# A change to a kernel

A Trainium2 kernel in raw Bass. Each change is traced through the code before it is run; then its result is given, and at the end why.

## The inputs

From the reference program:

~~~python
kernel_name = 'mk_adaln_ffn_d1_seqx_r8_919c57'
~~~

The reference program's inputs, by name, type and shape:

~~~text
x: float32 [16, 128, 128]
fside_Bx1x1024x16_0: float32 [16, 1, 128, 16]
cond_1024: float32 [16, 128]
L0_cond_W: float32 [128, 128]
L0_cond_fc_bias: float32 [128]
L0_ffn_gate_w: float32 [16, 128]
L0_ffn_up_w: float32 [16, 512, 128]
L0_ffn_up_b: float32 [16, 512]
L0_ffn_gw: float32 [16, 512, 128]
L0_ffn_gb: float32 [16, 512]
L0_ffn_down_w: float32 [16, 128, 512]
L0_ffn_down_b: float32 [16, 128]
L0_ffn_sh_gate_w: float32 [256, 128]
L0_ffn_sh_up_w: float32 [256, 128]
L0_ffn_sh_down_w: float32 [128, 256]
~~~

## The kernel

This version passes the check below.

~~~python
from contextlib import ExitStack
import concourse.bass as bass
from concourse import mybir
ALU = mybir.AluOpType
ACT = mybir.ActivationFunctionType
AX_X = mybir.AxisListType.X
F32 = mybir.dt.float32
BF16 = mybir.dt.bfloat16
I32 = mybir.dt.int32
P = 128
B = 16
T = B * P
R = 16
E = 16
CAP = T * 2 // E
CT = CAP // P
F = 512
FC = F // P
SH = 256
SC = SH // P
K = P // E
CH = T // K
HB = CH // P
ROW = P + E
UPPER = [4.0 ** (6 - n) for n in range(7)]
LOWER = [4.0 ** (7 - n) / 65536 for n in range(8)]
STEPS = len(UPPER) + len(LOWER)
C_WT, C_COND, C_FCB = 0, 128, 144
C_FIRST = C_FCB + 1
C_GATE, C_ID, C_J, C_UNIT = C_FIRST, C_FIRST + 240, C_FIRST + 368, C_FIRST + 369
C_NEXT = C_UNIT + 3 * STEPS
C_N = C_NEXT + 3 * STEPS
WARM = 8
IN_STEPS, OUT_STEPS = range(0, 14), range(2, STEPS)
SLOTS = B - len(OUT_STEPS)
GATE_AT = P - E
B_ONES, B_HALF, B_LOW, B_IOTA = 0, P, 2 * P, 3 * P
B_BLK = B_IOTA + P * B
B_N = B_BLK + E * B
S_G, S_U, S_D = 0, SH, 2 * SH
S_N = 3 * SH
G_G, G_U, G_GB, G_UB = 0, F, 2 * F, 2 * F + FC
G_N = 2 * F + 2 * FC
def moe_program(nc, xT, fsT, cf, cb, shw, wgu, wd, down_b, out):
    ctx = ExitStack()
    with ctx:
        def sb(name, shape, dt=F32):
            return ctx.enter_context(nc.sbuf_tensor(name, shape, dt))
        def sem(name):
            return ctx.enter_context(nc.semaphore(name))
        table = nc.dram_tensor("h_and_scores", (T, ROW), F32, kind="Internal").ap()
        xT_sb = sb("xT_sb", [P, B, P])
        fsT_sb = sb("fsT_sb", [R, B, P])
        cf_sb = sb("cf_sb", [P, C_N])
        cb_sb = sb("cb_sb", [P, B_N], BF16)
        sh_sb = sb("sh_sb", [P, S_N])
        db_sb = sb("db_sb", [P, E, P])
        wgu_sb = [sb(f"wgu{i}", [P, G_N]) for i in range(2)]
        wd_sb = [sb(f"wd{i}", [P, FC, P]) for i in range(2)]
        biasT = sb("biasT", [P, B])
        weff = sb("weff", [P, B, P])
        hT = sb("hT", [P, T])
        hrow = sb("hrow", [P, B, ROW])
        score = sb("score", [P, CH])
        cand = sb("cand", [P, 3])
        place = sb("place", [P, 1])
        place4 = sb("place4", [P, 1])
        passed = sb("passed", [P, 3])
        coarse = sb("coarse", [P, CH], mybir.dt.uint16)
        fine = sb("fine", [P, CH])
        signs = sb("signs", [P, CH])
        low_half = sb("low_half", [P, CH])
        hits = sb("hits", [P, 2, CH], BF16)
        cnt = sb("cnt", [P, 3], BF16)
        warm = sb("warm", [P, P], BF16)
        spare = sb("spare", [P, 2])
        rank_cnt = sb("rank_cnt", [P, 3], BF16)
        above = sb("above", [P, CH])
        equal = sb("equal", [P, CH])
        zeros = sb("zeros", [P, CH])
        ranks = sb("ranks", [P, 2, CH])
        slot = sb("slot", [P, CH])
        second = sb("second", [P, E, B])
        row_of = sb("row_of", [P, E, B], BF16)
        parts = sb("parts", [P, 2, E, B], BF16)
        sh_silu = [sb(f"sh_silu{i}", [P, SH]) for i in range(2)]
        sh_up = [sb(f"sh_up{i}", [P, SH]) for i in range(2)]
        sh_act = [sb(f"sh_act{i}", [P, SH]) for i in range(2)]
        first = sb("first", [P, B, P])
        onehot = [sb(f"onehot{i}", [P, P, B], BF16) for i in range(2)]
        parts_of = [sb(f"parts_of{i}", [P, CT, 4, B], BF16) for i in range(2)]
        idx_all = sb("idx_all", [P, E, CT], I32)
        idx_g = [sb(f"idx_g{i}", [P, CT], I32) for i in range(2)]
        idx_s = [sb(f"idx_s{i}", [P, CT], I32) for i in range(2)]
        rows = [sb(f"rows{i}", [P, CT, ROW]) for i in range(2)]
        weight = sb("weight", [P, E, CT])
        xinT = [sb(f"xinT{i}", [P, CAP]) for i in range(2)]
        silu = sb("silu", [P, FC, CAP])
        act_sb = [sb(f"act{i}", [P, FC, CAP]) for i in range(2)]
        y_raw = sb("y_raw", [P, CT, P])
        y_sb = [sb(f"y{i}", [P, CT, P]) for i in range(2)]
        bank = [ctx.enter_context(nc.psum_tensor(f"bank{i}", [P, 512], F32)) for i in range(8)]
        WT = cf_sb[:, C_WT:C_WT + P]
        ident = cf_sb[:, C_ID:C_ID + P]
        token = cf_sb[:, C_J:C_J + 1]
        ones = cb_sb[:, B_ONES:B_ONES + P]
        half = cb_sb[:, B_HALF:B_HALF + P]
        halves = score[:].bitcast(mybir.dt.uint16).rearrange("p (c two) -> p c two", two=2)
        lower = cb_sb[:, B_LOW:B_LOW + P]
        iota = cb_sb[:, B_IOTA:B_IOTA + P * B].rearrange("p (m b) -> p m b", b=B)
        block_at = cb_sb[:, B_BLK:B_BLK + E * B].rearrange("p (e b) -> p e b", b=B)
        ld_fs, ld_wt, ld_cf, ld_cb, warm_ready = (
            sem("ld_fs"), sem("ld_wt"), sem("ld_cf"), sem("ld_cb"), sem("warm_ready"))
        ld_x = [sem(f"ld_x{g}") for g in range(4)]
        ld_sh, ld_db = sem("ld_sh"), sem("ld_db")
        ld_wgu = [sem(f"ld_wgu{i}") for i in range(2)]
        ld_wd = [sem(f"ld_wd{i}") for i in range(2)]
        bias_ready, lowrank_ready, weff_ready = sem("bias_ready"), sem("lowrank_ready"), sem("weff_ready")
        y_ready, h_ready, hrow_T, hrow_ready = sem("y_ready"), sem("h_ready"), sem("hrow_T"), sem("hrow_ready")
        logits_ready, score_ready, scoreT, hscore_ready = (
            sem("logits_ready"), sem("score_ready"), sem("scoreT"), sem("hscore_ready"))
        counted, counted_act, summed, cand_ready, fine_ready, low_ready, coarse_ready = (
            sem("counted"), sem("counted_act"), sem("summed"), sem("cand_ready"), sem("fine_ready"), sem("low_ready"),
            sem("coarse_ready"))
        sh_gu, sh_up_ready, sh_act_ready, sh_down, first_ready = (
            sem("sh_gu"), sem("sh_up_ready"), sem("sh_act_ready"), sem("sh_down"), sem("first_ready"))
        rank_counted, offs_ready, slot_ready, slotT, chain = (
            sem("rank_counted"), sem("offs_ready"), sem("slot_ready"), sem("slotT"), sem("chain"))
        parts_ready, pool_turn, second_ready = sem("parts_ready"), sem("pool_turn"), sem("second_ready")
        table_done = [sem(f"table_done{i}") for i in range(2)]
        first_done = [sem(f"first_done{i}") for i in range(2)]
        onehot_ready, idx_summed, idx_ready = sem("onehot_ready"), sem("idx_summed"), sem("idx_ready")
        gathered = [sem(f"gathered{i}") for i in range(2)]
        scattered = [sem(f"scattered{i}") for i in range(2)]
        xin_T, xin_ready = sem("xin_T"), sem("xin_ready")
        gu_ready, silu_ready, act_ready = sem("gu_ready"), sem("silu_ready"), sem("act_ready")
        down_ready, y_read, y_done = sem("down_ready"), sem("y_read"), sem("y_done")
        def loads(s, e):
            return e // 2 * s + s
        UNROLL = 4
        TURNS = (E - 4) // UNROLL
        sh_bank = [bank[1], bank[7]]
        def shared_behind(n, finish, start):
            if n in OUT_STEPS:
                finish(OUT_STEPS.index(n))
            if n in IN_STEPS:
                start(IN_STEPS.index(n))
        def shared_slot(n, finish, start):
            if len(OUT_STEPS) + n < B:
                finish(len(OUT_STEPS) + n)
            if len(IN_STEPS) + n < B:
                start(len(IN_STEPS) + n)
        block = ctx.enter_context(nc.Block())
        @block.sync
        def _(sp):
            sp.dma_start(fsT_sb[:], fsT).then_inc(ld_fs, 16)
            for g in range(4):
                sp.dma_start(xT_sb[:, 4 * g:4 * g + 4, :], xT[:, 4 * g:4 * g + 4, :]).then_inc(ld_x[g], 16)
            sp.dma_start(cf_sb[:, C_FIRST:], cf[:, C_FIRST:]).then_inc(ld_cf, 16)
            sp.dma_start(cb_sb[:], cb).then_inc(ld_cb, 16)
            sp.dma_start(sh_sb[:], shw).then_inc(ld_sh, 16)
            for e in range(2):
                sp.dma_start(wgu_sb[e][:], wgu[e]).then_inc(ld_wgu[e], 16)
                sp.dma_start(wd_sb[e][:], wd[e]).then_inc(ld_wd[e], 16)
            sp.dma_start(db_sb[:], down_b.partition_broadcast(P)).then_inc(ld_db, 16)
            sp.wait_ge(hrow_ready, 4)
            sp.wait_ge(hscore_ready, 1)
            trows = table.rearrange("(b p) c -> p b c", p=P)
            for n in range(2):
                sp.dma_start(trows[:, 8 * n:8 * n + 8, :], hrow[:, 8 * n:8 * n + 8, :]).then_inc(table_done[n], 16)
            orows = out.rearrange("b p c -> p b c")
            for n in range(2):
                sp.wait_ge(first_ready, 8 * n + 8)
                sp.dma_start(orows[:, 8 * n:8 * n + 8, :], first[:, 8 * n:8 * n + 8, :]).then_inc(first_done[n], 16)
            def load_gu(e, p):
                sp.wait_ge(act_ready, e * FC - FC)
                sp.dma_start(wgu_sb[p][:], wgu[bass.ds(e, 1)].rearrange("o p c -> (o p) c")).then_inc(ld_wgu[p], 16)
            def load_d(e, p):
                sp.wait_ge(down_ready, e - 1)
                sp.dma_start(wd_sb[p][:], wd[bass.ds(e, 1)].rearrange("o p c d -> (o p) c d")).then_inc(ld_wd[p], 16)
            with sp.Fori(0, (E - 2) // 2) as i:
                for u in range(2):
                    load_gu(i * 2 + (2 + u), u)
                    load_d(i * 2 + (2 + u), u)
            for s in scattered:
                sp.wait_ge(s, 16 * CT * E // 2)
        @block.tensor
        def _(pe):
            def keep_warm(n, to=bank[7]):
                for _ in range(n):
                    pe.matmul(to[:, :], nc.const_aps.tensor(1.0, [P, P], BF16),
                              nc.const_aps.tensor(1.0, [P, 512], BF16), start=True, stop=True)
            keep_warm(WARM)
            def low_rank(g):
                for n in range(4):
                    f = fsT_sb[:, 4 * g + n, :]
                    mm = pe.matmul(bank[g][:, n * P:(n + 1) * P], f, f, start=True, stop=True)
                mm.then_inc(lowrank_ready, 1)
                keep_warm(1)
            def project(g):
                pe.wait_ge(weff_ready, g + 1)
                pe.wait_ge(ld_x[g], 16)
                for n in range(4):
                    mm = pe.matmul(bank[4 + g][:, n * P:(n + 1) * P], weff[:, 4 * g + n, :],
                                   xT_sb[:, 4 * g + n, :], start=True, stop=True)
                mm.then_inc(y_ready, 1)
            def logits(g):
                for k in range(g * 4 // HB, (g + 1) * 4 // HB):
                    pe.wait_ge(h_ready, max(HB * (k + 1), 4))
                    at = C_GATE + GATE_AT - E * k
                    mm = pe.matmul(bank[4][:, 0:CH], cf_sb[:, at:at + P], hT[:, k * CH:(k + 1) * CH],
                                   start=(k == 0), stop=(k == K - 1))
                if g == 3:
                    mm.then_inc(logits_ready, 1)
            def h_rows(g):
                for b in range(4 * g, 4 * g + 4):
                    tr = pe.transpose(bank[g][:, b % 4 * P:(b % 4 + 1) * P], hT[:, b * P:(b + 1) * P], ident)
                tr.then_inc(hrow_T, 1)
            pe.wait_ge(ld_fs, 16)
            low_rank(0)
            low_rank(1)
            project(0)
            low_rank(2)
            project(1)
            low_rank(3)
            project(2)
            pe.wait_ge(ld_cf, 16)
            logits(0)
            project(3)
            h_rows(0)
            logits(1)
            h_rows(1)
            logits(2)
            logits(3)
            h_rows(2)
            h_rows(3)
            def shared_in(t):
                if t > 1:
                    pe.wait_ge(sh_up_ready, t - 1)
                for c in range(2 * SC):
                    mm = pe.matmul(sh_bank[t % 2][:, c * P:(c + 1) * P], sh_sb[:, c * P:(c + 1) * P],
                                   hT[:, t * P:(t + 1) * P], start=True, stop=True)
                mm.then_inc(sh_gu, 1)
            def shared_out(t):
                if t:
                    pe.wait_ge(first_ready, t)
                pe.matmul(bank[2][:, 0:P], xT_sb[:, t, :], ident, start=True, stop=False)
                pe.wait_ge(sh_act_ready, t + 1)
                for c in range(SC):
                    mm = pe.matmul(bank[2][:, 0:P], sh_act[t % 2][:, c * P:(c + 1) * P],
                                   sh_sb[:, S_D + c * P:S_D + (c + 1) * P], start=False, stop=(c == SC - 1))
                mm.then_inc(sh_down, 1)
            def sum_counts(n):
                pe.wait_ge(counted, n + 1)
                pe.matmul(bank[0][:, 0:2], ones, cnt[:, 0:2], start=True, stop=True)
                pe.wait_ge(counted_act, n + 1)
                pe.matmul(bank[0][:, 2:3], half, cnt[:, 2:3], start=True, stop=True).then_inc(summed, 1)
            pe.wait_ge(ld_cb, 16)
            pe.wait_ge(ld_sh, 16)
            pe.wait_ge(hrow_ready, 3)
            keep_warm(4)
            pe.wait_ge(score_ready, 1)
            for h in range(HB):
                tr = pe.transpose(bank[5][:, h * P:(h + 1) * P], score[:, h * P:(h + 1) * P], ident)
            tr.then_inc(scoreT, 1)
            keep_warm(5)
            for n in range(STEPS):
                sum_counts(n)
                shared_behind(n, shared_out, shared_in)
            slot_n = iter(range(SLOTS))
            def shared_next():
                shared_slot(next(slot_n), shared_out, shared_in)
            pe.wait_ge(rank_counted, 1)
            pe.matmul(bank[0][:, 8:10], lower, rank_cnt[:, 1:3], start=True, stop=False)
            pe.matmul(bank[0][:, 8:10], ones, rank_cnt[:, 0:2], start=False, stop=True).then_inc(offs_ready, 1)
            shared_next()
            pe.wait_ge(slot_ready, 1)
            for h in range(HB):
                tr = pe.transpose(bank[3][:, h * P:(h + 1) * P], slot[:, h * P:(h + 1) * P], ident)
            tr.then_inc(slotT, 1)
            keep_warm(6, bank[6])
            def sum_indices(e, p, ahead):
                pe.wait_ge(onehot_ready, e + 1)
                if ahead:
                    pe.wait_ge(idx_ready, e)
                for b in range(B):
                    mm = pe.matmul(bank[0][:, 0:4 * CT], onehot[p][:, :, b],
                                   parts_of[p][:, :, :, b].rearrange("p n q -> p (n q)"),
                                   start=(b == 0), stop=(b == B - 1))
                mm.then_inc(idx_summed, 1)
            def transpose_rows(e, p, ahead):
                pe.wait_ge(gathered[p], loads(16 * CT, e))
                if ahead:
                    pe.wait_ge(xin_ready, e)
                for c in range(CT):
                    tr = pe.transpose(bank[3][:, c * P:(c + 1) * P], rows[p][:, c, 0:P], ident)
                tr.then_inc(xin_T, 1)
            def gate_up(e, p, ahead):
                pe.wait_ge(xin_ready, e + 1)
                pe.wait_ge(ld_wgu[p], loads(16, e))
                for f in range(FC):
                    if ahead:
                        pe.wait_ge(act_ready, e * FC + (f + 1 - FC))
                    pe.matmul(bank[4 + f][:, 0:CAP], wgu_sb[p][:, G_G + f * P:G_G + (f + 1) * P], xinT[p][:],
                              start=True, stop=True)
                    pe.matmul(bank[4 + f][:, CAP:2 * CAP], wgu_sb[p][:, G_U + f * P:G_U + (f + 1) * P],
                              xinT[p][:], start=True, stop=True).then_inc(gu_ready, 1)
            def down(e, p, ahead):
                pe.wait_ge(act_ready, e * FC + FC)
                pe.wait_ge(ld_wd[p], loads(16, e))
                if ahead:
                    pe.wait_ge(y_read, e)
                for c in range(CT):
                    for f in range(FC):
                        mm = pe.matmul(bank[2][:, c * P:(c + 1) * P], act_sb[p][:, f, c * P:(c + 1) * P],
                                       wd_sb[p][:, f, :], start=(f == 0), stop=(f == FC - 1))
                mm.then_inc(down_ready, 1)
            def expert(e, p):
                transpose_rows(e + 1, 1 - p, True)
                gate_up(e, p, True)
                sum_indices(e + 3, 1 - p, True)
                down(e - 1, 1 - p, True)
            sum_indices(0, 0, False)
            shared_next()
            keep_warm(2, bank[6])
            sum_indices(1, 1, True)
            shared_next()
            keep_warm(4, bank[6])
            sum_indices(2, 0, True)
            keep_warm(4, bank[6])
            transpose_rows(0, 0, False)
            pe.wait_ge(sh_up_ready, B)
            gate_up(0, 0, False)
            transpose_rows(1, 1, True)
            sum_indices(3, 1, True)
            pe.wait_ge(first_ready, B)
            with pe.Fori(0, TURNS) as i:
                for u in range(UNROLL):
                    expert(i * UNROLL + (1 + u), (1 + u) % 2)
            for e in range(E - 3, E):
                if e + 1 < E:
                    transpose_rows(e + 1, 1 - e % 2, True)
                gate_up(e, e % 2, True)
                down(e - 1, 1 - e % 2, True)
            down(E - 1, 1, True)
        @block.scalar
        def _(act):
            act.dma_start(cf_sb[:, 0:C_FIRST], cf[:, 0:C_FIRST]).then_inc(ld_wt, 16)
            act.wait_ge(warm_ready, 1)
            act.activation(spare[:, 0:1], warm[:, 0:1], ACT.Gelu)
            act.wait_ge(bias_ready, 1)
            for b in range(B):
                if b % 4 == 0:
                    act.wait_ge(y_ready, b // 4 + 1)
                act.activation(hT[:, b * P:(b + 1) * P], bank[4 + b // 4][:, b % 4 * P:(b % 4 + 1) * P],
                               ACT.Gelu, bias=biasT[:, b:b + 1]).then_inc(h_ready, 1)
            act.wait_ge(logits_ready, 1)
            act.activation(score[:], bank[4][:, 0:CH], ACT.Sigmoid).then_inc(score_ready, 1)
            act.wait_ge(score_ready, 1)
            def second_part():
                act.wait_ge(second_ready, 1)
                act.activation(parts[:, 0], second[:], ACT.Copy, scale=token).then_inc(parts_ready, 1)
            def count_third(n):
                act.wait_ge(cand_ready, n + 1)
                if n:
                    act.wait_ge(summed, n)
                if n == 1:
                    act.wait_ge(coarse_ready, 1)
                if n == len(UPPER):
                    act.wait_ge(fine_ready, 1)
                with nc.allow_low_precision(reason="integers up to 256"):
                    data = (coarse[:] if n else halves[:, :, 1]) if n < len(UPPER) else fine[:]
                    act.activation(signs[:], data, ACT.Sign,
                                   bias=cand[:, 2:3], accum_out=cnt[:, 2:3]).then_inc(counted_act, 1)
            def shared_read(t):
                act.wait_ge(sh_gu, t + 1)
                if t > 1:
                    act.wait_ge(sh_act_ready, t - 1)
                act.activation(sh_silu[t % 2][:], sh_bank[t % 2][:, 0:SH], ACT.Silu)
                act.activation(sh_up[t % 2][:], sh_bank[t % 2][:, SH:2 * SH], ACT.Copy).then_inc(sh_up_ready, 1)
            def shared_y(t):
                act.wait_ge(sh_down, t + 1)
                act.activation(first[:, t, :], bank[2][:, 0:P], ACT.Copy).then_inc(first_ready, 1)
            count_third(0)
            act.activation(coarse[:], halves[:, :, 1], ACT.Copy).then_inc(coarse_ready, 1)
            act.activation(spare[:, 1:2], warm[:, 0:1], ACT.Silu)
            act.activation(low_half[:], halves[:, :, 0], ACT.Copy, scale=1.0 / 65536).then_inc(low_ready, 1)
            for n in range(1, STEPS):
                count_third(n)
                shared_behind(n - 1, shared_y, shared_read)
                if n == 1:
                    act.wait_ge(scoreT, 1)
                    act.activation(hrow[:, :, P:ROW].rearrange("p (k h) e -> p h k e", h=HB),
                                   bank[5][:, 0:CH].rearrange("p (h k e) -> p h k e", h=HB, k=K), ACT.Copy
                                   ).then_inc(hscore_ready, 1)
            shared_behind(STEPS - 1, shared_y, shared_read)
            for n in range(SLOTS):
                if n == 1:
                    second_part()
                shared_slot(n, shared_y, shared_read)
            def read_rows(e, p, ahead):
                act.wait_ge(gathered[p], loads(16 * CT, e))
                act.activation(weight[:, bass.ds(e, 1), :].rearrange("p o c -> p (o c)"),
                               rows[p][:, :, bass.ds(P + e, 1)].rearrange("p c o -> p (c o)"), ACT.Copy)
                act.wait_ge(xin_T, e + 1)
                if ahead:
                    act.wait_ge(gu_ready, e * FC - FC)
                act.activation(xinT[p][:], bank[3][:, 0:CAP], ACT.Copy).then_inc(xin_ready, 1)
            def silus(e, p, ahead):
                for f in range(FC):
                    act.wait_ge(gu_ready, e * FC + (f + 1))
                    if ahead:
                        act.wait_ge(act_ready, e * FC + (f + 1 - FC))
                    act.activation(silu[:, f, :], bank[4 + f][:, 0:CAP], ACT.Silu,
                                   bias=wgu_sb[p][:, G_GB + f:G_GB + f + 1]).then_inc(silu_ready, 1)
            act.wait_ge(ld_wgu[0], 16)
            read_rows(0, 0, False)
            silus(0, 0, False)
            read_rows(1, 1, False)
            with act.Fori(0, TURNS) as i:
                for u in range(UNROLL):
                    e = i * UNROLL + (1 + u)
                    read_rows(e + 1, u % 2, True)
                    act.wait_ge(ld_wgu[1 - u % 2], loads(16, e))
                    silus(e, 1 - u % 2, True)
            for e in range(E - 3, E):
                if e + 1 < E:
                    read_rows(e + 1, (e + 1) % 2, True)
                act.wait_ge(ld_wgu[e % 2], loads(16, e))
                silus(e, e % 2, True)
        @block.gpsimd
        def _(pool):
            def shared_mul(t, p, ahead):
                pool.wait_ge(sh_up_ready, t + 1)
                if ahead:
                    pool.wait_ge(sh_down, t - 1)
                pool.tensor_tensor(sh_act[p][:], sh_silu[p][:], sh_up[p][:], ALU.mult).then_inc(sh_act_ready, 1)
            for t in range(2):
                shared_mul(t, t, False)
            with pool.Fori(1, len(IN_STEPS) // 2) as i:
                for u in range(2):
                    shared_mul(i * 2 + u, u, True)
            pool.wait_ge(second_ready, 1)
            pool.wait_ge(ld_cb, 16)
            pool.tensor_tensor(parts[:, 1], second[:], block_at, ALU.mult).then_inc(parts_ready, 1)
            shared_mul(B - 2, 0, True)
            def gather(e, p, ahead):
                pool.wait_ge(idx_ready, e + 1)
                if ahead:
                    pool.wait_ge(xin_ready, e - 1)
                pool.sem_inc(pool_turn, 1)
                for c in range(CT):
                    pool.indirect_dma_start(rows[p][:, c, :], None, table,
                                            bass.IndirectOffsetOnAxis(ap=idx_g[p][:, c:c + 1], axis=0)
                                            ).then_inc(gathered[p], 16)
            def scatter(e, p):
                pool.wait_ge(y_done, e + 1)
                pool.wait_ge(scattered[1 - p], (e + 1) // 2 * (16 * CT))
                pool.sem_inc(pool_turn, 1)
                for c in range(CT):
                    pool.indirect_dma_start(out.rearrange("b p c -> (b p) c"),
                                            bass.IndirectOffsetOnAxis(ap=idx_s[p][:, c:c + 1], axis=0),
                                            y_sb[p][:, c, :], None, compute_op=ALU.add
                                            ).then_inc(scattered[p], 16)
            for n in range(2):
                pool.wait_ge(table_done[n], 16)
            gather(0, 0, False)
            shared_mul(B - 1, 1, True)
            gather(1, 1, False)
            gather(2, 0, True)
            gather(3, 1, True)
            for n in range(2):
                pool.wait_ge(first_done[n], 16)
            with pool.Fori(0, TURNS) as i:
                for u in range(UNROLL):
                    gather(i * UNROLL + (4 + u), u % 2, True)
                    scatter(i * UNROLL + u, u % 2)
            for e in range(E - 4, E):
                scatter(e, e % 2)
        @block.vector
        def _(dve):
            linked = [0]
            def link(ins):
                linked[0] += 1
                ins.then_inc(chain, 1)
                dve.wait_ge(chain, linked[0])
            dve.memset(warm[:], 0.0).then_inc(warm_ready, 1)
            dve.memset(zeros[:], 0.0)
            dve.memset(rank_cnt[:], 0.0)
            dve.wait_ge(ld_wt, 16)
            dve.tensor_scalar(biasT[:], cf_sb[:, C_COND:C_COND + B], cf_sb[:, C_FCB:C_FCB + 1], None, ALU.add
                              ).then_inc(bias_ready, 1)
            for g in range(4):
                dve.wait_ge(lowrank_ready, g + 1)
                dve.scalar_tensor_tensor(weff[:, 4 * g:4 * g + 4, :],
                                         bank[g][:, :].rearrange("p (b o) -> p b o", b=4), 1.0 / (P * R),
                                         WT[:, None, :].broadcast_to([P, 4, P]), ALU.mult, ALU.add
                                         ).then_inc(weff_ready, 1)
            for g in range(4):
                dve.wait_ge(hrow_T, g + 1)
                dve.tensor_copy(hrow[:, 4 * g:4 * g + 4, 0:P], bank[g][:, :].rearrange("p (b o) -> p b o", b=4)
                                ).then_inc(hrow_ready, 1)
            dve.wait_ge(ld_cf, 16)
            link(dve.tensor_copy(cand[:], cf_sb[:, C_NEXT:C_NEXT + 3]))
            dve.engine_nop().then_inc(cand_ready, 1)
            dve.wait_ge(ld_cb, 16)
            for p in range(2):
                dve.tensor_scalar(parts_of[p][:, 0, 0, :], block_at[:, 0, :], 0.0, token, ALU.mult, ALU.add)
                dve.tensor_copy(parts_of[p][:, 0, 1, :], block_at[:, 0, :])
                link(dve.memset(parts_of[p][:, 1, 0:2, :], 0.0))
            dve.wait_ge(score_ready, 1)
            for n in range(STEPS):
                upper = n < len(UPPER)
                data = (coarse[:] if n else halves[:, :, 1]) if upper else fine[:]
                first_step = n in (0, len(UPPER))
                last_step = n in (len(UPPER) - 1, STEPS - 1)
                if n == 1:
                    dve.wait_ge(coarse_ready, 1)
                for j in range(2):
                    c = dve.tensor_scalar(hits[:, j, :], data, cand[:, j:j + 1], -CH / 2, ALU.is_ge, ALU.add,
                                          accum_out=cnt[:, j:j + 1])
                c.then_inc(counted, 1)
                if not first_step:
                    link(dve.tensor_scalar(place4[:], place[:], 4.0, None, ALU.mult))
                dve.wait_ge(summed, n + 1)
                link(dve.tensor_scalar(passed[:], bank[0][:, 0:3], float(CAP - T // 2),
                                       0.0 if first_step else place4[:], ALU.is_ge, ALU.add,
                                       accum_out=place[:]))
                if not last_step:
                    unit = C_UNIT + 3 * n
                    nxt = C_NEXT + 3 * (n + 1)
                    dve.scalar_tensor_tensor(cand[:], cf_sb[:, unit:unit + 3], place[:],
                                             cf_sb[:, nxt:nxt + 3], ALU.mult, ALU.add).then_inc(cand_ready, 1)
                    dve.wait_ge(cand_ready, n + 2)
                elif upper:
                    dve.wait_ge(low_ready, 1)
                    dve.scalar_tensor_tensor(fine[:], coarse[:], place[:], low_half[:], ALU.subtract,
                                             ALU.add).then_inc(fine_ready, 1)
                    nxt = C_NEXT + 3 * (n + 1)
                    dve.tensor_copy(cand[:], cf_sb[:, nxt:nxt + 3]).then_inc(cand_ready, 1)
                    dve.wait_ge(cand_ready, n + 2)
            link(dve.tensor_scalar(place4[:], place[:], LOWER[-1], None, ALU.mult))
            dve.tensor_scalar(above[:], fine[:], place4[:], None, ALU.is_gt)
            link(dve.tensor_scalar(equal[:], fine[:], place4[:], None, ALU.is_equal))
            dve.tensor_tensor_scan(ranks[:, 0, :], above[:], zeros[:], 0.0, ALU.add, ALU.add)
            link(dve.tensor_tensor_scan(ranks[:, 1, :], equal[:], zeros[:], 0.0, ALU.add, ALU.add))
            dve.tensor_copy(rank_cnt[:, 1:3], ranks[:, :, CH - 1]).then_inc(rank_counted, 1)
            dve.wait_ge(offs_ready, 1)
            dve.scalar_tensor_tensor(above[:], ranks[:, 0, :], bank[0][:, 8:9], above[:], ALU.add, ALU.mult)
            link(dve.scalar_tensor_tensor(equal[:], ranks[:, 1, :], bank[0][:, 9:10], equal[:], ALU.add, ALU.mult))
            dve.tensor_tensor(slot[:], above[:], equal[:], ALU.add).then_inc(slot_ready, 1)
            dve.wait_ge(slotT, 1)
            at = bank[3][:, 0:CH].rearrange("p (b e) -> p e b", e=E)
            dve.tensor_scalar(second[:], at, float(P), None, ALU.is_gt).then_inc(second_ready, 1)
            dve.wait_ge(second_ready, 1)
            link(dve.scalar_tensor_tensor(row_of[:], second[:], -float(P), at, ALU.mult, ALU.add))
            def one_hot(e, p, ahead):
                if ahead:
                    dve.wait_ge(idx_summed, e - 1)
                dve.tensor_tensor(onehot[p][:], iota, row_of[:, bass.ds(e, 1), :].broadcast_to([P, P, B]),
                                  ALU.is_equal)
                if not ahead:
                    dve.wait_ge(parts_ready, 2)
                of = parts[:, :, bass.ds(e, 1), :].rearrange("p q o b -> p (q o) b")
                dve.tensor_copy(parts_of[p][:, 1, 2:4, :], of)
                dve.tensor_scalar(parts_of[p][:, 0, 2:4, :], of, -1.0, None, ALU.mult).then_inc(onehot_ready, 1)
            def indices(e, p, ahead):
                dve.wait_ge(idx_summed, e + 1)
                if ahead:
                    dve.wait_ge(gathered[p], loads(16 * CT, e - 2))
                pair = bank[0][:, 0:4 * CT].rearrange("p (n q) -> p n q", q=4)
                with nc.allow_low_precision(reason="token numbers"):
                    dve.tensor_reduce(idx_all[:, bass.ds(e, 1), :].rearrange("p o c -> p (o c)"), pair, AX_X,
                                      ALU.add)
                    dve.tensor_reduce(idx_g[p][:], pair, AX_X, ALU.add).then_inc(idx_ready, 1)
            def gated(e, p, ahead):
                if ahead:
                    dve.wait_ge(down_ready, e - 1)
                for f in range(FC):
                    dve.wait_ge(silu_ready, e * FC + (f + 1))
                    dve.scalar_tensor_tensor(act_sb[p][:, f, :], bank[4 + f][:, CAP:2 * CAP],
                                             wgu_sb[p][:, G_UB + f:G_UB + f + 1], silu[:, f, :],
                                             ALU.add, ALU.mult).then_inc(act_ready, 1)
            def weighted(e, p):
                dve.wait_ge(down_ready, e + 1)
                dve.wait_ge(y_done, e)
                dve.tensor_tensor(y_raw[:], bank[2][:, 0:CT * P].rearrange("p (c d) -> p c d", c=CT),
                                  db_sb[:, bass.ds(e, 1), :].broadcast_to([P, CT, P]), ALU.add
                                  ).then_inc(y_read, 1)
                dve.wait_ge(scattered[p], e // 2 * (16 * CT))
                dve.tensor_copy(idx_s[p][:], idx_all[:, bass.ds(e, 1), :].rearrange("p o c -> p (o c)"))
                dve.wait_ge(y_read, e + 1)
                for c in range(CT):
                    last = dve.tensor_scalar(y_sb[p][:, c, :], y_raw[:, c, :],
                                             weight[:, bass.ds(e, 1), c], None, ALU.mult)
                last.then_inc(y_done, 1)
            one_hot(0, 0, False)
            indices(0, 0, False)
            one_hot(1, 1, False)
            one_hot(2, 0, True)
            indices(1, 1, False)
            dve.wait_ge(ld_db, 16)
            dve.wait_ge(ld_wgu[0], 16)
            one_hot(3, 1, True)
            indices(2, 0, True)
            gated(0, 0, False)
            indices(3, 1, True)
            with dve.Fori(0, TURNS) as i:
                for u in range(UNROLL):
                    e = i * UNROLL + (1 + u)
                    p = (1 + u) % 2
                    one_hot(e + 3, 1 - p, True)
                    dve.wait_ge(ld_wgu[p], loads(16, e))
                    gated(e, p, True)
                    indices(e + 3, 1 - p, True)
                    weighted(e - 1, 1 - p)
            for e in range(E - 3, E):
                dve.wait_ge(ld_wgu[e % 2], loads(16, e))
                gated(e, e % 2, True)
                weighted(e - 1, 1 - e % 2)
            weighted(E - 1, 1)
def kernel(x, fside_Bx1x1024x16_0, cond_1024, L0_cond_W, L0_cond_fc_bias, L0_ffn_gate_w, L0_ffn_up_w, L0_ffn_up_b,
           L0_ffn_gw, L0_ffn_gb, L0_ffn_down_w, L0_ffn_down_b, L0_ffn_sh_gate_w, L0_ffn_sh_up_w, L0_ffn_sh_down_w):
    import ml_dtypes
    import numpy as np
    import concourse.bacc as bacc
    from concourse.bass_utils import run_bass_kernel_spmd
    f32 = np.float32
    p = np.arange(P)
    cf = np.zeros((P, C_N), f32)
    cf[:, C_WT:C_WT + P] = np.transpose(L0_cond_W)
    cf[:, C_COND:C_COND + B] = np.transpose(cond_1024)
    cf[:, C_FCB] = L0_cond_fc_bias
    cf[:, C_GATE + GATE_AT:C_GATE + GATE_AT + E] = np.transpose(L0_ffn_gate_w)
    cf[:, C_ID:C_ID + P] = np.eye(P)
    cf[:, C_J] = p
    for n in range(STEPS):
        unit = (UPPER + LOWER)[n]
        half = 0.5 if n < len(UPPER) else 0.5 / 65536
        cf[:, C_UNIT + 3 * n:C_UNIT + 3 * n + 3] = unit, unit, -unit
        cf[:, C_NEXT + 3 * n:C_NEXT + 3 * n + 3] = unit, 2 * unit, half - 3 * unit
    cb = np.zeros((P, B_N), f32)
    same = p[:, None] % E == p[None, :] % E
    cb[:, B_ONES:B_ONES + P] = same
    cb[:, B_HALF:B_HALF + P] = 0.5 * same
    cb[:, B_LOW:B_LOW + P] = same & (p[:, None] // E < p[None, :] // E)
    cb[:, B_IOTA:B_IOTA + P * B] = np.repeat(p + 1, B)
    cb[:, B_BLK:B_BLK + E * B] = np.tile((P * np.arange(B)).reshape(K, HB).T.ravel(), E)
    cb = cb.astype(ml_dtypes.bfloat16)
    def down_layout(w):
        h = w.shape[-1]
        v = np.swapaxes(np.asarray(w), -1, -2)
        v = v.reshape(v.shape[:-2] + (h // P, P, P))
        return np.ascontiguousarray(np.moveaxis(v, -3, -2))
    def bias_layout(v):
        return np.moveaxis(np.asarray(v).reshape(E, FC, P), 1, 2)
    arrays = {
        "xT": np.ascontiguousarray(np.transpose(x, (2, 0, 1))),
        "fsT": np.ascontiguousarray(np.transpose(np.asarray(fside_Bx1x1024x16_0)[:, 0], (2, 0, 1))),
        "cf": cf,
        "cb": cb,
        "shw": np.concatenate([np.transpose(L0_ffn_sh_gate_w), np.transpose(L0_ffn_sh_up_w),
                               down_layout(L0_ffn_sh_down_w).reshape(P, SH)], axis=1),
        "wgu": np.concatenate([np.swapaxes(np.asarray(L0_ffn_gw), 1, 2), np.swapaxes(np.asarray(L0_ffn_up_w), 1, 2),
                               bias_layout(L0_ffn_gb), bias_layout(L0_ffn_up_b)], axis=2),
        "wd": down_layout(L0_ffn_down_w),
        "down_b": np.ascontiguousarray(L0_ffn_down_b),
    }
    nc = bacc.Bacc("TRN2", target_bir_lowering=False, num_devices=1)
    args = [nc.dram_tensor(f"in_{n}", a.shape, mybir.dt.from_np(a.dtype), kind="ExternalInput").ap()
            for n, a in arrays.items()]
    out = nc.dram_tensor("out_0", (B, P, P), F32, kind="ExternalOutput").ap()
    moe_program(nc, *args, out)
    r = run_bass_kernel_spmd(nc, [{f"in_{n}": a for n, a in arrays.items()}], core_ids=[0])
    return r.results[0]["out_0"]
~~~

## The check

Each version is built for the chip and then run in the instruction-level simulator with its race detector on. The run must end, and the outputs must be finite and agree with the reference within bounds. A version can fail by a data race, a semaphore race, a deadlock, NaN or inf, wrong values, a read of memory that it has not written, or a refusal by the build. The simulator fills memory that was never written with NaN and refuses most reads of bytes that still belong to an earlier tile.

## Change 1, to the kernel above

~~~diff
--- before.py
+++ after.py
@@ -7,6 +7,7 @@
 F32 = mybir.dt.float32
 BF16 = mybir.dt.bfloat16
 I32 = mybir.dt.int32
+F32R = mybir.dt.float32r
 P = 128
 B = 16
 T = B * P
@@ -55,7 +56,7 @@
         cb_sb = sb("cb_sb", [P, B_N], BF16)
         sh_sb = sb("sh_sb", [P, S_N])
         db_sb = sb("db_sb", [P, E, P])
-        wgu_sb = [sb(f"wgu{i}", [P, G_N]) for i in range(2)]
+        wgu_sb = [sb(f"wgu{i}", [P, G_N]) for i in range(4)]
         wd_sb = [sb(f"wd{i}", [P, FC, P]) for i in range(2)]
         biasT = sb("biasT", [P, B])
         weff = sb("weff", [P, B, P])
@@ -93,8 +94,11 @@
         idx_g = [sb(f"idx_g{i}", [P, CT], I32) for i in range(2)]
         idx_s = [sb(f"idx_s{i}", [P, CT], I32) for i in range(2)]
         rows = [sb(f"rows{i}", [P, CT, ROW]) for i in range(2)]
-        weight = sb("weight", [P, E, CT])
-        xinT = [sb(f"xinT{i}", [P, CAP]) for i in range(2)]
+        weight = [sb(f"weight{i}", [P, CT]) for i in range(4)]
+        x_hi = [sb(f"x_hi{i}", [P, CAP], F32R) for i in range(2)]
+        x_lo = [sb(f"x_lo{i}", [P, CAP], F32R) for i in range(2)]
+        w_hi = [sb(f"w_hi{i}", [P, 2 * F], F32R) for i in range(2)]
+        w_lo = [sb(f"w_lo{i}", [P, 2 * F], F32R) for i in range(2)]
         silu = sb("silu", [P, FC, CAP])
         act_sb = [sb(f"act{i}", [P, FC, CAP]) for i in range(2)]
         y_raw = sb("y_raw", [P, CT, P])
@@ -113,7 +117,7 @@
             sem("ld_fs"), sem("ld_wt"), sem("ld_cf"), sem("ld_cb"), sem("warm_ready"))
         ld_x = [sem(f"ld_x{g}") for g in range(4)]
         ld_sh, ld_db = sem("ld_sh"), sem("ld_db")
-        ld_wgu = [sem(f"ld_wgu{i}") for i in range(2)]
+        ld_wgu = [sem(f"ld_wgu{i}") for i in range(4)]
         ld_wd = [sem(f"ld_wd{i}") for i in range(2)]
         bias_ready, lowrank_ready, weff_ready = sem("bias_ready"), sem("lowrank_ready"), sem("weff_ready")
         y_ready, h_ready, hrow_T, hrow_ready = sem("y_ready"), sem("h_ready"), sem("hrow_T"), sem("hrow_ready")
@@ -132,11 +136,12 @@
         onehot_ready, idx_summed, idx_ready = sem("onehot_ready"), sem("idx_summed"), sem("idx_ready")
         gathered = [sem(f"gathered{i}") for i in range(2)]
         scattered = [sem(f"scattered{i}") for i in range(2)]
-        xin_T, xin_ready = sem("xin_T"), sem("xin_ready")
+        xin_T, x_hi_ready, x_lo_ready = sem("xin_T"), sem("x_hi_ready"), sem("x_lo_ready")
+        w_hi_ready, w_lo_ready = sem("w_hi_ready"), sem("w_lo_ready")
         gu_ready, silu_ready, act_ready = sem("gu_ready"), sem("silu_ready"), sem("act_ready")
         down_ready, y_read, y_done = sem("down_ready"), sem("y_read"), sem("y_done")
-        def loads(s, e):
-            return e // 2 * s + s
+        def loads(s, e, slots=2):
+            return e // slots * s + s
         UNROLL = 4
         TURNS = (E - 4) // UNROLL
         sh_bank = [bank[1], bank[7]]
@@ -162,6 +167,8 @@
             for e in range(2):
                 sp.dma_start(wgu_sb[e][:], wgu[e]).then_inc(ld_wgu[e], 16)
                 sp.dma_start(wd_sb[e][:], wd[e]).then_inc(ld_wd[e], 16)
+            for e in range(2, 4):
+                sp.dma_start(wgu_sb[e][:], wgu[e]).then_inc(ld_wgu[e], 16)
             sp.dma_start(db_sb[:], down_b.partition_broadcast(P)).then_inc(ld_db, 16)
             sp.wait_ge(hrow_ready, 4)
             sp.wait_ge(hscore_ready, 1)
@@ -173,15 +180,17 @@
                 sp.wait_ge(first_ready, 8 * n + 8)
                 sp.dma_start(orows[:, 8 * n:8 * n + 8, :], first[:, 8 * n:8 * n + 8, :]).then_inc(first_done[n], 16)
             def load_gu(e, p):
-                sp.wait_ge(act_ready, e * FC - FC)
+                sp.wait_ge(act_ready, e * FC - 3 * FC)
                 sp.dma_start(wgu_sb[p][:], wgu[bass.ds(e, 1)].rearrange("o p c -> (o p) c")).then_inc(ld_wgu[p], 16)
             def load_d(e, p):
                 sp.wait_ge(down_ready, e - 1)
                 sp.dma_start(wd_sb[p][:], wd[bass.ds(e, 1)].rearrange("o p c d -> (o p) c d")).then_inc(ld_wd[p], 16)
-            with sp.Fori(0, (E - 2) // 2) as i:
-                for u in range(2):
-                    load_gu(i * 2 + (2 + u), u)
-                    load_d(i * 2 + (2 + u), u)
+            with sp.Fori(0, TURNS) as i:
+                for u in range(UNROLL):
+                    load_gu(i * UNROLL + (4 + u), u)
+                    load_d(i * UNROLL + (2 + u), u % 2)
+            for e in range(E - 2, E):
+                load_d(e, e % 2)
             for s in scattered:
                 sp.wait_ge(s, 16 * CT * E // 2)
         @block.tensor
@@ -291,20 +300,23 @@
             def transpose_rows(e, p, ahead):
                 pe.wait_ge(gathered[p], loads(16 * CT, e))
                 if ahead:
-                    pe.wait_ge(xin_ready, e)
+                    pe.wait_ge(x_lo_ready, e)
                 for c in range(CT):
                     tr = pe.transpose(bank[3][:, c * P:(c + 1) * P], rows[p][:, c, 0:P], ident)
                 tr.then_inc(xin_T, 1)
             def gate_up(e, p, ahead):
-                pe.wait_ge(xin_ready, e + 1)
-                pe.wait_ge(ld_wgu[p], loads(16, e))
+                pe.wait_ge(x_lo_ready, e + 1)
+                pe.wait_ge(w_lo_ready, e * 2 + 2)
                 for f in range(FC):
                     if ahead:
                         pe.wait_ge(act_ready, e * FC + (f + 1 - FC))
-                    pe.matmul(bank[4 + f][:, 0:CAP], wgu_sb[p][:, G_G + f * P:G_G + (f + 1) * P], xinT[p][:],
-                              start=True, stop=True)
-                    pe.matmul(bank[4 + f][:, CAP:2 * CAP], wgu_sb[p][:, G_U + f * P:G_U + (f + 1) * P],
-                              xinT[p][:], start=True, stop=True).then_inc(gu_ready, 1)
+                    for n in range(2):
+                        w = slice(n * F + f * P, n * F + (f + 1) * P)
+                        to = bank[4 + f][:, n * CAP:(n + 1) * CAP]
+                        pe.matmul(to, w_hi[p][:, w], x_hi[p][:], start=True, stop=False)
+                        pe.matmul(to, w_hi[p][:, w], x_lo[p][:], start=False, stop=False)
+                        mm = pe.matmul(to, w_lo[p][:, w], x_hi[p][:], start=False, stop=True)
+                    mm.then_inc(gu_ready, 1)
             def down(e, p, ahead):
                 pe.wait_ge(act_ready, e * FC + FC)
                 pe.wait_ge(ld_wd[p], loads(16, e))
@@ -398,36 +410,54 @@
                 if n == 1:
                     second_part()
                 shared_slot(n, shared_y, shared_read)
-            def read_rows(e, p, ahead):
+            def read_rows(e, p, slot, ahead):
                 act.wait_ge(gathered[p], loads(16 * CT, e))
-                act.activation(weight[:, bass.ds(e, 1), :].rearrange("p o c -> p (o c)"),
+                act.activation(weight[slot][:],
                                rows[p][:, :, bass.ds(P + e, 1)].rearrange("p c o -> p (c o)"), ACT.Copy)
                 act.wait_ge(xin_T, e + 1)
                 if ahead:
                     act.wait_ge(gu_ready, e * FC - FC)
-                act.activation(xinT[p][:], bank[3][:, 0:CAP], ACT.Copy).then_inc(xin_ready, 1)
-            def silus(e, p, ahead):
+                act.activation(x_hi[p][:], bank[3][:, 0:CAP], ACT.Copy).then_inc(x_hi_ready, 1)
+            def upper_weights(e, n, p, slot, ahead):
+                if n == 0:
+                    act.wait_ge(ld_wgu[slot], loads(16, e, 4))
+                    if ahead:
+                        act.wait_ge(gu_ready, e * FC - FC)
+                act.activation(w_hi[p][:, n * F:(n + 1) * F], wgu_sb[slot][:, n * F:(n + 1) * F], ACT.Copy
+                               ).then_inc(w_hi_ready, 1)
+            def silus(e, p, slot, ahead, next_slot, then=True):
                 for f in range(FC):
                     act.wait_ge(gu_ready, e * FC + (f + 1))
                     if ahead:
                         act.wait_ge(act_ready, e * FC + (f + 1 - FC))
                     act.activation(silu[:, f, :], bank[4 + f][:, 0:CAP], ACT.Silu,
-                                   bias=wgu_sb[p][:, G_GB + f:G_GB + f + 1]).then_inc(silu_ready, 1)
-            act.wait_ge(ld_wgu[0], 16)
-            read_rows(0, 0, False)
-            silus(0, 0, False)
-            read_rows(1, 1, False)
+                                   bias=wgu_sb[slot][:, G_GB + f:G_GB + f + 1]).then_inc(silu_ready, 1)
+                    if then and f in (0, 2):
+                        upper_weights(e + 1, f // 2, 1 - p, next_slot, ahead)
+            def scaled(e, p, slot):
+                act.wait_ge(y_read, e + 1)
+                act.wait_ge(scattered[p], e // 2 * (16 * CT))
+                for c in range(CT):
+                    y = act.activation(y_sb[p][:, c, :], y_raw[:, c, :], ACT.Copy,
+                                       scale=weight[slot][:, c:c + 1])
+                y.then_inc(y_done, 1)
+            for n in range(2):
+                upper_weights(0, n, 0, 0, False)
+            read_rows(0, 0, 0, False)
+            silus(0, 0, 0, False, 1)
+            read_rows(1, 1, 1, False)
             with act.Fori(0, TURNS) as i:
                 for u in range(UNROLL):
                     e = i * UNROLL + (1 + u)
-                    read_rows(e + 1, u % 2, True)
-                    act.wait_ge(ld_wgu[1 - u % 2], loads(16, e))
-                    silus(e, 1 - u % 2, True)
+                    read_rows(e + 1, u % 2, (2 + u) % 4, True)
+                    silus(e, 1 - u % 2, (1 + u) % 4, True, (2 + u) % 4)
+                    scaled(e - 1, u % 2, u)
             for e in range(E - 3, E):
                 if e + 1 < E:
-                    read_rows(e + 1, (e + 1) % 2, True)
-                act.wait_ge(ld_wgu[e % 2], loads(16, e))
-                silus(e, e % 2, True)
+                    read_rows(e + 1, (e + 1) % 2, (e + 1) % 4, True)
+                silus(e, e % 2, e % 4, True, (e + 1) % 4, e + 1 < E)
+                scaled(e - 1, (e - 1) % 2, (e - 1) % 4)
+            scaled(E - 1, 1, 3)
         @block.gpsimd
         def _(pool):
             def shared_mul(t, p, ahead):
@@ -447,7 +477,7 @@
             def gather(e, p, ahead):
                 pool.wait_ge(idx_ready, e + 1)
                 if ahead:
-                    pool.wait_ge(xin_ready, e - 1)
+                    pool.wait_ge(x_hi_ready, e - 1)
                 pool.sem_inc(pool_turn, 1)
                 for c in range(CT):
                     pool.indirect_dma_start(rows[p][:, c, :], None, table,
@@ -573,52 +603,62 @@
                     dve.tensor_reduce(idx_all[:, bass.ds(e, 1), :].rearrange("p o c -> p (o c)"), pair, AX_X,
                                       ALU.add)
                     dve.tensor_reduce(idx_g[p][:], pair, AX_X, ALU.add).then_inc(idx_ready, 1)
-            def gated(e, p, ahead):
+            def gated(e, p, slot, ahead):
                 if ahead:
                     dve.wait_ge(down_ready, e - 1)
                 for f in range(FC):
                     dve.wait_ge(silu_ready, e * FC + (f + 1))
                     dve.scalar_tensor_tensor(act_sb[p][:, f, :], bank[4 + f][:, CAP:2 * CAP],
-                                             wgu_sb[p][:, G_UB + f:G_UB + f + 1], silu[:, f, :],
+                                             wgu_sb[slot][:, G_UB + f:G_UB + f + 1], silu[:, f, :],
                                              ALU.add, ALU.mult).then_inc(act_ready, 1)
-            def weighted(e, p):
+            def lower_rows(e, p):
+                dve.wait_ge(x_hi_ready, e + 1)
+                dve.tensor_tensor(x_lo[p][:], bank[3][:, 0:CAP], x_hi[p][:], ALU.subtract).then_inc(x_lo_ready, 1)
+            def lower_weights(e, p, slot):
+                for n in range(2):
+                    dve.wait_ge(w_hi_ready, e * 2 + (n + 1))
+                    dve.tensor_tensor(w_lo[p][:, n * F:(n + 1) * F], wgu_sb[slot][:, n * F:(n + 1) * F],
+                                      w_hi[p][:, n * F:(n + 1) * F], ALU.subtract).then_inc(w_lo_ready, 1)
+            def biased(e, p):
                 dve.wait_ge(down_ready, e + 1)
                 dve.wait_ge(y_done, e)
+                dve.wait_ge(scattered[p], e // 2 * (16 * CT))
+                dve.tensor_copy(idx_s[p][:], idx_all[:, bass.ds(e, 1), :].rearrange("p o c -> p (o c)"))
                 dve.tensor_tensor(y_raw[:], bank[2][:, 0:CT * P].rearrange("p (c d) -> p c d", c=CT),
                                   db_sb[:, bass.ds(e, 1), :].broadcast_to([P, CT, P]), ALU.add
                                   ).then_inc(y_read, 1)
-                dve.wait_ge(scattered[p], e // 2 * (16 * CT))
-                dve.tensor_copy(idx_s[p][:], idx_all[:, bass.ds(e, 1), :].rearrange("p o c -> p (o c)"))
-                dve.wait_ge(y_read, e + 1)
-                for c in range(CT):
-                    last = dve.tensor_scalar(y_sb[p][:, c, :], y_raw[:, c, :],
-                                             weight[:, bass.ds(e, 1), c], None, ALU.mult)
-                last.then_inc(y_done, 1)
             one_hot(0, 0, False)
             indices(0, 0, False)
             one_hot(1, 1, False)
             one_hot(2, 0, True)
             indices(1, 1, False)
+            lower_weights(0, 0, 0)
             dve.wait_ge(ld_db, 16)
-            dve.wait_ge(ld_wgu[0], 16)
             one_hot(3, 1, True)
             indices(2, 0, True)
-            gated(0, 0, False)
+            lower_rows(0, 0)
+            gated(0, 0, 0, False)
+            lower_weights(1, 1, 1)
             indices(3, 1, True)
+            lower_rows(1, 1)
             with dve.Fori(0, TURNS) as i:
                 for u in range(UNROLL):
                     e = i * UNROLL + (1 + u)
                     p = (1 + u) % 2
+                    lower_rows(e + 1, 1 - p)
                     one_hot(e + 3, 1 - p, True)
-                    dve.wait_ge(ld_wgu[p], loads(16, e))
-                    gated(e, p, True)
+                    gated(e, p, (1 + u) % 4, True)
+                    lower_weights(e + 1, 1 - p, (2 + u) % 4)
                     indices(e + 3, 1 - p, True)
-                    weighted(e - 1, 1 - p)
+                    biased(e - 1, 1 - p)
             for e in range(E - 3, E):
-                dve.wait_ge(ld_wgu[e % 2], loads(16, e))
-                gated(e, e % 2, True)
-                weighted(e - 1, 1 - e % 2)
-            weighted(E - 1, 1)
+                if e + 1 < E:
+                    lower_rows(e + 1, 1 - e % 2)
+                gated(e, e % 2, e % 4, True)
+                if e + 1 < E:
+                    lower_weights(e + 1, 1 - e % 2, (e + 1) % 4)
+                biased(e - 1, 1 - e % 2)
+            biased(E - 1, 1)
 def kernel(x, fside_Bx1x1024x16_0, cond_1024, L0_cond_W, L0_cond_fc_bias, L0_ffn_gate_w, L0_ffn_up_w, L0_ffn_up_b,
            L0_ffn_gw, L0_ffn_gb, L0_ffn_down_w, L0_ffn_down_b, L0_ffn_sh_gate_w, L0_ffn_sh_up_w, L0_ffn_sh_down_w):
     import ml_dtypes
~~~

### Trace

1. The hunks, in order.
- `F32R` is added, and `wgu_sb` and `ld_wgu` go from 2 slots to 4.
- `weight` becomes four [P, 2] tiles. `xinT` becomes `x_hi`/`x_lo`, 2 each. `w_hi`/`w_lo` [P, 1024] are new, 2 each.
- `xin_ready` is split into `x_hi_ready`/`x_lo_ready`. `w_hi_ready`/`w_lo_ready` are new. `loads` takes a slot count.
- sync: experts 2 and 3 are loaded early, `load_gu` runs four ahead, and `load_d` stays two ahead with a tail.
- tensor: `transpose_rows` waits on `x_lo_ready`; `gate_up` does three matmuls per half of banks 4..7.
- scalar: `upper_weights` and `scaled` are new; `read_rows` and `silus` take slots.
- gpsimd: `gather` waits on `x_hi_ready`.
- vector: `lower_rows` and `lower_weights` are new; `weighted` becomes `biased`; the `ld_wgu` waits go.

2. Space. Added: `wgu` 2×4128 = 8256 bytes, `w_hi`/`w_lo` 4×4096 = 16384, x tiles 2048 net, `weight` −96. That is about 26 KiB. The largest old tiles (`xT_sb`, `fsT_sb`, `db_sb`, `wgu`, `weff`, `hT`, `first`, `onehot`, `act` at about 8 KiB each, `hrow` 9 KiB, and the smaller ones) come to about 140 KiB. About 167 KiB is well below the usable 208 KiB.

3. Operands. The Trainium skill allows VectorE one tensor input from PSUM; `lower_rows` reads `bank[3]` and `x_hi[p]`, so only one is there. The outputs `x_hi`, `x_lo`, `w_hi`, `w_lo` are SBUF. All three matmuls pair F32R with F32R, CAP = 256 columns. Every F32R operand is produced by an instruction writing F32R, so rounding happens at the writer. No new reduction or accumulator output appears. The skill does not say more on float32r operands of ScalarE or VectorE; some doubt over the build remains.

4. Arithmetic. hi·hi + hi·lo + lo·hi drops only lo·lo. If the copy does not round, lo is zero. In a bank, the gate chain (`start=True`, False, False) ends before the up chain starts. The second start clears the bank's bits, but nothing is added to the gate columns afterwards and their data stay. The chain is sound.

5. First trips, scalar and vector. Scalar `upper_weights(0, n, 0, 0)` waits `ld_wgu[0]` ≥ 16 and raises `w_hi_ready` to 2. Vector `lower_weights(0,0,0)` waits for 1 and 2 and raises `w_lo_ready` to 2. `read_rows(0)` needs `gathered[0]` ≥ 32 and `xin_T` ≥ 1. Vector has already done `indices(0)`, so `gather(0)` is not held. Vector `indices(2)` needs `idx_summed` ≥ 3 and `gathered[0]` ≥ 32; tensor reaches `sum_indices(2)` before `transpose_rows(0)`. Then `lower_rows(0,0)` gives `x_lo_ready` 1 and `gate_up(0)` runs.

6. Does `silus(0)` with weights in the middle lock against vector? After f = 0 scalar waits `ld_wgu[1]` ≥ 16, a load issued at the start. `gated(0)` consumes silus; then `lower_weights(1)` needs `w_hi_ready` 3 and 4, both raised inside `silus(0)`. `indices(3)` needs `sum_indices(3)`, which follows `transpose_rows(1)`, waiting only `x_lo_ready` ≥ 1. `lower_rows(1)` needs `x_hi_ready` 2 from `read_rows(1)`, next on scalar. No wait points forward.

7. Loop trip e = 1. Tensor `transpose_rows(2)` needs `x_lo_ready` ≥ 2. `gate_up(1)` needs `w_lo_ready` ≥ 4 and `act_ready` ≥ 1..4. Scalar `read_rows(2, 0, 2)` waits `gu_ready` ≥ 4, so `gate_up(0)` is finished with `x_hi[0]`. Vector `lower_rows(2,0)` follows `x_hi_ready` 3, which also frees `x_lo[0]`. `one_hot(4)` lets `sum_indices(4)` run, then `down(0)`, `biased(0)` (`y_read` 1), and `scaled(0,0,0)` (`y_done` 1). Vector's next wait for `x_hi_ready` 4 sits behind `scaled(0)` on scalar, which needs only the `y_read` already given. In general `biased(e-1)` waits `y_done` ≥ e−1, given by `scaled(e-2)` one trip earlier.

8. Is `w_hi[p]` overwritten early? `upper_weights(e,0)` waits `gu_ready` ≥ 4e−4, which is the end of `gate_up(e-2)`; that matmul group had waited `w_lo_ready`, so vector's read is also over. The second half has no wait but follows on scalar's strict FIFO queue. `w_lo[p]` is written after `w_hi_ready` 2e+1, hence after the same event. With `ahead` False only experts 0 and 1 occur, on fresh slots.

9. Slots. With e = 4i+1+u: `silus` slot (1+u)%4 = e%4, next (2+u)%4 = (e+1)%4, `scaled(e-1)` slot u, parity u%2. All match. `weight` holds experts e−1, e, e+1 at once, three of four slots. The scale read follows `y_read`, itself behind `x_hi_ready` through vector, so the write of the weight has completed.

10. sync. `load_gu(4,0)` waits `act_ready` ≥ 4, so expert 0's bias reads by `gated(0)` and, through `silu_ready` and `gu_ready`, all splits of slot 0 are done. For e = 15 the wait is 48, `gated(11)`, slot 3. `upper_weights(4)` waits loads(16,4,4) = 32. `load_d(e)` now stands behind `load_gu(e+2)`, which waits 4e−4, `gated(e-2)`; its own wait `down_ready` ≥ e−1 implies that already. The loop covers wgu 4..15 and wd 2..13, the tail 14 and 15. No circular wait.

11. Removed `ld_wgu` waits on vector: `gated(e)` reads `wgu_sb[slot]` biases after `silu_ready`, itself after scalar's `ld_wgu` wait in `upper_weights(e,0)`. Covered.

12. `bank[3]`: scalar reads after `xin_T`, vector after `x_hi_ready`, tensor rewrites after `x_lo_ready` ≥ e. The three accesses are serial, so no collision. `rows[p]`: `gather(e)` waits `x_hi_ready` ≥ e−1, so the transposes and the weight read of e−2 are past.

13. Scatter. Pool waits `y_done` ≥ e+1 from scalar; `idx_s` was copied on vector before the `y_read` operation. The copy waits `scattered[p]` for e−2, and `scaled` waits likewise before writing `y_sb[p]`. `y_raw` is rewritten only after `y_done` ≥ e. Scatter e cannot add to `scattered[p]` before these waits pass, because it needs `y_done` e+1. Each semaphore has one raising engine or one DMA stream.

14. Tail. e = 13 and 14 read ahead; e = 15 skips by `e + 1 < E` and `then` False. `biased(14)`, `biased(15)`, `scaled(14,0,2)` and `scaled(15,1,3)` close the counts, `scattered` reaching 256 each.

15. Weighing: no fault found. The riskiest new access is the overwrite of `w_hi[p]` while the array may still use it, closed by `act.wait_ge(gu_ready, e * FC - FC)` in `upper_weights`. The remaining doubt is a build rule on float32r. The forecast is a pass.

Verdict before the run: it passes the check (chance of passing: 85 in 100).

### Result

The version passed the check.

## Why change 1 passed

A near version failed with a data race:

~~~text
RaceCondition: Single-core race (core 0)
WRITE(idx_s0) without proper synchronization with prior op READ(idx_s0) that updates scattered0 to 16, but this WRITE only waited on scattered0 >= 0.
Prior Instruction I-1845 :  PL DMACopy out=[dt.float32@out_0_set:[[128, 2048], [1, 128]]] in=[dt.float32@y0_set:[[256, 128], [1, 128]], dt.int32@idx_s0_set:[[2, 128], [1, 1]], R[Pool_last_index_1843]] queue=qPoolDynamic mode=Copy oob_is_err=True cce_op=AluOpType.add single_packet=False ant_dge_precooked=False  update:S[scattered0]+=16
Current Instruction I-2432 : DVE TensorCopy out=[dt.int32@idx_s0_set:[[2, 128], [1, 2]]] in=[dt.int32@idx_all_set:R[DVE_tmp_2435][[32, 128], [1, 2]]] 
~~~

From that version to this one (the hunks that bear on the fault; 3 others are left out):

~~~diff
--- before.py
+++ after.py
@@ -623,4 +623,5 @@
                 dve.wait_ge(down_ready, e + 1)
                 dve.wait_ge(y_done, e)
+                dve.wait_ge(scattered[p], e // 2 * (16 * CT))
                 dve.tensor_copy(idx_s[p][:], idx_all[:, bass.ds(e, 1), :].rearrange("p o c -> p (o c)"))
                 dve.tensor_tensor(y_raw[:], bank[2][:, 0:CT * P].rearrange("p (c d) -> p c d", c=CT),
~~~

The easiest place to break was the rewrite of `idx_s[p]`. The change splits the old `weighted`: VectorE keeps the index copy in `biased`, and the scaling moves to ScalarE in `scaled`. Pool's scatter still reads `idx_s[p]` by DMA, so the copy needs a wait of its own. `dve.wait_ge(scattered[p], e // 2 * (16 * CT))` gives it. For e = 2 it demands 32, which is both 16-increment DMAs of `scatter(0, 0)`.

The near version had no such wait in `biased`, and the one that this version has in `scaled` could not replace it. `scaled(2)` runs only after `y_read` reaches 3, which `biased(2)` raises after its copy, so its wait cannot protect that copy. Of the other two waits, `down_ready` ≥ 3 says nothing of a scatter, and `y_done` ≥ 2 shows that experts 0 and 1 were scaled, not that scatter 0 finished.

The message names the missing order: the DVE copy I-2432 writes `idx_s0` after Pool's I-1845 read it, and waited only on `scattered0 >= 0`. I-1845 is likely the first half of `scatter(0, 0)` and I-2432 the copy for expert 2. Before the change, the same wait stood directly before the copy in `weighted`.

The rule comes from the message and the code; the DMA page agrees that only the full count means a DMA is done.

On a chip. No chip run of this version is shown, and a pass in the simulator leaves that open.

The trace in hindsight. The forecast was right. Step 13 decided it: it names the `scattered[p]` wait before the `idx_s` copy as well as the one before `y_sb[p]`.

Step 2 is false in "come to about 140 KiB" and "About 167 KiB": the old tiles add up to about 128 KiB, so with 26 KiB added the total is about 154 KiB, still below 208.

Step 6 is false in "waiting only `x_lo_ready` ≥ 1": `transpose_rows(1)` also waits `gathered[1]` ≥ 32. `gather(1)` needs `idx_ready` ≥ 2, raised by `indices(1)` earlier on VectorE, so no cycle follows.

Step 13 is false in "Each semaphore has one raising engine or one DMA stream": `parts_ready` is raised by ScalarE in `second_part` and by Pool. The change leaves it alone, and its waiter asks for the full 2, so no harm follows.

The run settles the doubt of step 3: the build accepts these float32r operands.

To carry over. When a block that rewrites a DMA's index tile and its data tile is split between two engines, check that each engine waits for the earlier DMA's full count, itself or through a semaphore raised behind such a wait, before its own write.
